# Transformer layer: latent attention with ALiBi, 4-bit gated feed-forward, 16 batches

A Trainium2 kernel in raw Bass, and a series of changes to it. Each change is traced through the code, then its result is given.

The kernel runs 16 batch items through attention and a gated feed-forward block, with step `t` doing attention for item `t` and the output projection and feed-forward for item `t - 1`. Weights are unpacked and split into high and low fp16 halves once in `prepare`; then come `step(0)`, a hardware loop over the middle steps, and two closing steps. The tensor engine fills four `dense` banks, two `score` banks, `psO` and `psSum`; the scalar engine writes high halves, tanh and exp; the vector engine writes low halves, row maxima and norms; GpSimd computes powers and residual sums; the sync engine issues all loads and stores. Output tiles pass through the two halves of `stage`, are stored from there, and are counted on `out0` and `out1`. Ordering between engines is by hand-counted semaphores; within the steps `val` derives most of the thresholds from `COUNTS`.

## The inputs

The reference program's inputs, by name, type and shape:

~~~text
L0_attn_hidden_states: float32 [16, 512, 512]
L0_attn_Wq_down: float32 [384, 512]
L0_attn_Wq_up: float32 [512, 384]
L0_attn_Wkv_down: float32 [128, 512]
L0_attn_k_up: float32 [16, 128, 32]
L0_attn_v_up: float32 [16, 128, 32]
L0_attn_Wo: float32 [512, 512]
L0_ffn_gate_up_packed: int32 [2816, 64]
L0_ffn_gate_up_scales: float16 [4, 2816]
L0_ffn_down_packed: int32 [512, 176]
L0_ffn_down_scales: float16 [11, 512]
~~~

## The kernel

This version passes the check below.

~~~python
from contextlib import ExitStack
import concourse.bass as bass
import numpy as np
from concourse import mybir
B, L, D = 16, 512, 512
H, HD = 16, 32
RQ, RKV = 384, 128
I = 1408
P = 128
NT = L // P
KC = D // P
HG = P // HD
NG = H // HG
MI = I // P
GROUPS = D // P
UNITS = 2 * MI + MI
S_X, S_W, S_WQ, S_W4 = 2.0 ** 4, 2.0 ** 8, 2.0 ** 6, 2.0 ** 6
S_C, S_QK, S_V, S_H = 2.0 ** 4, 2.0 ** 4, 2.0 ** 6, 2.0 ** -8
S_SCORE = S_QK * S_QK
ROW_MAX = 1024.0
FP8_SCALE = 2.0 ** 6
EPS, RMS_EPS = 1e-5, 1e-6
COUNTS = {
    "dense": (0, 18, 52, 52), "free": (0, 18, 52, 52), "hi": (0, 13, 17, 17),
    "mx": (0, 64, 64, 64), "mxfree": (0, 64, 64, 64), "mh": (0, 1, 1, 1), "mrow": (0, 16, 16, 16),
    "st": (0, 64, 64, 64), "exp": (0, 64, 64, 64), "pv": (0, 4, 4, 4), "on": (0, 4, 4, 4),
    "oh": (0, 4, 4, 4), "ol": (0, 4, 4, 4), "stk": (0, 384, 384, 384), "xin": (16, 16, 16, 0),
    "xres": (64, 0, 64, 64), "ln1": (4, 4, 4, 0), "ve": (1, 1, 7, 6), "rs": (1, 1, 7, 6),
    "z2": (0, 0, 4, 4), "add2": (0, 0, 4, 4), "ln3": (0, 0, 4, 4),
    "po": (0, 0, 4, 4), "out0": (0, 0, 32, 32), "out1": (0, 0, 32, 32), "tanh": (0, 0, 11, 11), "hh": (0, 0, 11, 11),
    "hl": (0, 0, 11, 11), "chain": (8, 12, 44, 36),
}
ATT_JOBS = {"P1": 0, "C": 4, "Q": 5, "K": 9, "V": 13, "MT": 17}
BOTH_JOBS = {"P1": 0, "WO": 4, "C": 8, "Q": 9, "K": 13, "V": 17, "X2": 21, "F": 25, "MT": 35, "G": 36, "D": 48}
FFN_JOBS = {"WO": 0, "X2": 4, "F": 8, "D": 30}
F_EARLY = 5
def layer_program(nc, x, wq_down, wq_up_t, wkv_down_t, k_up_t, v_up_t, wo_t, gu_packed, gu_scales,
                  dn_packed, dn_scales, aug_q, aug_k, mask_max, tri, eye32, eye16, eye_big, out):
    f32, f16, bf16 = mybir.dt.float32, mybir.dt.float16, mybir.dt.bfloat16
    i32, fp8 = mybir.dt.int32, mybir.dt.float8e4
    ACT, ALU = mybir.ActivationFunctionType, mybir.AluOpType
    ctx = ExitStack()
    with ctx:
        def sb(name, shape, dt):
            return ctx.enter_context(nc.sbuf_tensor(name, shape, dt))
        wq = sb("wq", [P, 2, KC, D], f16)
        wkv = sb("wkv", [P, 2, KC, RKV], f16)
        kup = sb("kup", [P, 2, D], f16)
        vup = sb("vup", [P, 2, D], f16)
        wo = sb("wo", [P, 2, KC, D], f16)
        wgu = sb("wgu", [P, 2, KC, 2 * I], f16)
        wdn = sb("wdn", [P, 2, MI, D], f16)
        xin = sb("xin", [P, NT, D], f32)
        x1 = sb("x1", [P, NT, D], f32)
        stage = sb("stage", [P, 2, D], f32)
        tb = sb("tb", [P, 2, L], f32)
        rec = sb("rec", [P, L], f32)
        ct = sb("ct", [P, 2, L], f16)
        qst = sb("qst", [P, H, L], f16)
        kst = sb("kst", [P, H, L], f16)
        HT0 = NT * D
        P0 = HT0 + 2 * MI * L // 2
        O0 = P0 + HG * L
        X20 = O0 + 2 * KC * L // 2
        arena = sb("arena", [P, X20 + 2 * KC * L // 2], f32)
        v = arena[:, 0:HT0].rearrange("p (a b) -> p a b", a=NT)
        z = v
        ht = arena[:, HT0:P0].bitcast(f16).rearrange("p (s a b) -> p s a b", s=2, a=MI)
        qk = arena[:, HT0:HT0 + 4 * NG * L // 2].bitcast(f16).rearrange("p (s a b) -> p s a b", s=4, a=NG)
        prob = arena[:, P0:O0].rearrange("p (a b) -> p a b", a=HG)
        xt = arena[:, P0:O0].bitcast(f16).rearrange("p (s a b) -> p s a b", s=2, a=KC)
        ot = arena[:, O0:X20].bitcast(f16).rearrange("p (s a b) -> p s a b", s=2, a=NG)
        xn2 = arena[:, O0:X20].rearrange("p (a b) -> p a b", a=NT)
        x2t = arena[:, X20:X20 + KC * L].bitcast(f16).rearrange("p (s a b) -> p s a b", s=2, a=KC)
        GUW, DNW = 2 * MI * (D // 8), KC * (I // 8)
        W = GUW + DNW
        packed = arena[:, 0:W].bitcast(i32)
        bits1 = arena[:, W:2 * W].bitcast(i32)
        bits2 = arena[:, 2 * W:3 * W].bitcast(i32)
        codes = arena[:, 3 * W:5 * W].bitcast(i32).rearrange("p (e w) -> p e w", e=2)
        codes8 = arena[:, 3 * W:5 * W].bitcast(fp8).rearrange("p (e w) -> p e w", e=2)
        wblk = arena[:, 5 * W:5 * W + 4 * D].rearrange("p (r a b) -> p r a b", r=4, a=4)
        qf = qst[:, :, :].rearrange("p a b -> p (a b)").bitcast(f32)
        kf = kst[:, :, :].rearrange("p a b -> p (a b)").bitcast(f32)
        raw_wqd = qf[:, 0:3 * D].rearrange("p (a b) -> p a b", a=3)
        raw_wqu = qf[:, 3 * D:6 * D].rearrange("p (a b) -> p a b", a=3)
        raw_kup = qf[:, 6 * D:7 * D]
        raw_vup = qf[:, 7 * D:8 * D]
        raw_wkv = kf[:, 0:D].rearrange("p (a b) -> p a b", a=KC)
        raw_wo = kf[:, D:5 * D].rearrange("p (a b) -> p a b", a=KC)
        sc16 = sb("sc16", [P, 2 * MI * GROUPS + KC * MI], f16)
        sc32 = sb("sc32", [P, 2 * MI * GROUPS + KC * MI], f32)
        mmax = sb("mmax", [P, L], bf16)
        tri_sb = sb("tri_sb", [P, P], f16)
        id32 = sb("id32", [P, P], f32)
        id16 = sb("id16", [P, P], f16)
        idbig = sb("idbig", [P, P], f16)
        ones = sb("ones", [P, HD], f32)
        mcol = sb("mcol", [P, H * NT], f32)
        mh = sb("mh", [P, H * NT], f16)
        mrow = sb("mrow", [H * NT, P], f16)
        half = sb("half", [P, NT], f32)
        st6 = {n: sb("st6_" + n, [P, NT, 6], f32) for n in ("ln1", "ln2", "ln3", "lo")}
        mv = {n: sb("mv_" + n, [P, NT, 2], f32) for n in ("ln1", "ln2", "ln3", "lo")}
        ve = {n: sb("ve_" + n, [P, NT], f32) for n in ("ln1", "ln2", "ln3", "lo")}
        rs = {n: sb("rs_" + n, [P, NT], f32) for n in ("ln1", "ln2", "ln3", "lo")}
        def ps(name):
            return ctx.enter_context(nc.psum_tensor(name, [P, 512], f32))
        dense = [ps(f"dense{i}") for i in range(4)]
        score = [ps(f"score{i}") for i in range(2)]
        psO, psSum = ps("psO"), ps("psSum")
        sem = {n: ctx.enter_context(nc.semaphore("s_" + n)) for n in COUNTS}
        s_w = ctx.enter_context(nc.semaphore("s_w"))
        s_w4 = ctx.enter_context(nc.semaphore("s_w4"))
        s_const = ctx.enter_context(nc.semaphore("s_const"))
        s_aug = ctx.enter_context(nc.semaphore("s_aug"))
        s_passed_v = ctx.enter_context(nc.semaphore("s_passed_v"))
        s_passed_t = ctx.enter_context(nc.semaphore("s_passed_t"))
        s_ones = ctx.enter_context(nc.semaphore("s_ones"))
        s_half = ctx.enter_context(nc.semaphore("s_half"))
        s_bits = ctx.enter_context(nc.semaphore("s_bits"))
        s_prep_mm = ctx.enter_context(nc.semaphore("s_prep_mm"))
        s_prep_hi = ctx.enter_context(nc.semaphore("s_prep_hi"))
        s_prep_lo = ctx.enter_context(nc.semaphore("s_prep_lo"))
        s_raw_hi = ctx.enter_context(nc.semaphore("s_raw_hi"))
        s_raw_lo = ctx.enter_context(nc.semaphore("s_raw_lo"))
        s_blk_a = ctx.enter_context(nc.semaphore("s_blk_a"))
        s_blk_v = ctx.enter_context(nc.semaphore("s_blk_v"))
        def val(name, t, k):
            pre, n0, nb, n_last = COUNTS[name]
            if isinstance(t, int) and t == 0:
                return pre + k
            if isinstance(t, int) and t == B:
                return pre + n0 + nb * (B - 2) + n_last + k
            return nb * t + (pre + n0 - nb + k)
        def jobs(t):
            if isinstance(t, int) and t == 0:
                return ATT_JOBS
            return FFN_JOBS if isinstance(t, int) and t == B else BOTH_JOBS
        def job_f(t, m, up):
            j = jobs(t)
            if "G" in j and m >= F_EARLY:
                return j["G"] + 2 * (m - F_EARLY) + up
            return j["F"] + 2 * m + up
        def bank(t, n):
            pre, n0, nb, n_last = COUNTS["dense"]
            start = 0 if isinstance(t, int) and t == 0 else n0
            return (start + n) % 4
        def terms(w, a, n):
            out_ = []
            for c in range(n):
                out_ += [(w(0, c), a(0, c)), (w(0, c), a(1, c)), (w(1, c), a(0, c))]
            return out_
        def block_of(u, g):
            if u < 2 * MI:
                w0, k = (D // 8) * u + 16 * g, GROUPS * u + g
            else:
                m = u - 2 * MI
                w0, k = GUW + (I // 8) * g + 16 * m, 2 * MI * GROUPS + MI * g + m
            return codes8[:, :, 4 * w0:4 * w0 + 64], k
        def unit_dst(u, s):
            if u < 2 * MI:
                return wgu[:, s, :, P * u:P * u + P]
            return wdn[:, s, u - 2 * MI, :].rearrange("p (a b) -> p a b", a=4)
        block = ctx.enter_context(nc.Block())
        @block.tensor
        def _(pe):
            def open_job(t, n):
                if isinstance(t, int) and t == 0 and n < 4:
                    return
                pe.wait_ge(sem["free"], val("free", t, n - 3))
            def products(dst, tt, first=True, last=True):
                for k, (w, a) in enumerate(tt):
                    ins = nc.tensor.matmul(dst, w, a, start=first and k == 0, stop=last and k == len(tt) - 1)
                return ins
            def transposes(t, n, src):
                for i in range(NT):
                    ins = nc.tensor.transpose(dense[bank(t, n)][:, P * i:P * i + P], src(i), id32[:, :])
                ins.then_inc(sem["dense"], 1)
            def prepare():
                pe.wait_ge(s_const, 80)
                pe.wait_ge(s_w, 96)
                for c in range(KC):
                    for r in range(3):
                        ins = nc.tensor.matmul(dense[c][:, :], raw_wqd[:, r, P * c:P * c + P], raw_wqu[:, r, :],
                                               start=r == 0, stop=r == 2)
                    ins.then_inc(s_prep_mm, 1)
                for u in range(UNITS):
                    pe.wait_ge(s_prep_lo, u + 1)
                    pe.wait_ge(s_blk_v if u % 2 else s_blk_a, 4 * (u // 2) + 4)
                    for g in range(4):
                        ins = nc.tensor.transpose(dense[u % 4][:, P * g:P * g + P], wblk[:, u % 4, g, :], id32[:, :])
                    ins.then_inc(s_prep_mm, 1)
                pe.wait_ge(s_prep_lo, KC + UNITS)
                pe.wait_ge(s_raw_lo, 4)
            def step(t, att, ffn, nxt):
                j = jobs(t)
                if att:
                    pe.wait_ge(sem["ln1"], val("ln1", t, 0) if not (isinstance(t, int) and t == 0) else 4)
                    for c in range(KC):
                        open_job(t, j["P1"] + c)
                        transposes(t, j["P1"] + c, lambda i: xin[:, i, P * c:P * c + P])
                if ffn:
                    pe.wait_ge(sem["ol"], val("ol", t, 0))
                    for i in range(NT):
                        open_job(t, j["WO"] + i)
                        products(dense[bank(t, j["WO"] + i)][:, :],
                                 terms(lambda s, c: ot[:, s, c, P * i:P * i + P], lambda s, c: wo[:, s, c, :], KC)
                                 ).then_inc(sem["dense"], 1)
                if att:
                    pe.wait_ge(sem["free"], val("free", t, j["P1"] + 4))
                    open_job(t, j["C"])
                    products(dense[bank(t, j["C"])][:, :],
                             terms(lambda s, c: wkv[:, s, c, :], lambda s, c: xt[:, s, c, :], KC)
                             ).then_inc(sem["dense"], 1)
                    for g in range(NG):
                        open_job(t, j["Q"] + g)
                        products(dense[bank(t, j["Q"] + g)][:, :],
                                 terms(lambda s, c: wq[:, s, c, P * g:P * g + P], lambda s, c: xt[:, s, c, :], KC)
                                 ).then_inc(sem["dense"], 1)
                    pe.wait_ge(sem["free"], val("free", t, j["C"] + 1))
                    for g in range(NG):
                        open_job(t, j["K"] + g)
                        products(dense[bank(t, j["K"] + g)][:, :],
                                 terms(lambda s, c: kup[:, s, P * g:P * g + P], lambda s, c: ct[:, s, :], 1)
                                 ).then_inc(sem["dense"], 1)
                    for i in range(NT):
                        open_job(t, j["V"] + i)
                        products(dense[bank(t, j["V"] + i)][:, :],
                                 terms(lambda s, c: ct[:, s, P * i:P * i + P], lambda s, c: vup[:, s, :], 1)
                                 ).then_inc(sem["dense"], 1)
                if ffn:
                    pe.wait_ge(sem["ln3"], val("ln3", t, 4))
                    for c in range(KC):
                        open_job(t, j["X2"] + c)
                        transposes(t, j["X2"] + c, lambda i: xn2[:, i, P * c:P * c + P])
                    pe.wait_ge(sem["free"], val("free", t, j["X2"] + 4))
                def ffn_up(m, up, a, b):
                    n = job_f(t, m, up)
                    if a == 0:
                        open_job(t, n)
                    col = I * up + P * m
                    tt = terms(lambda s, c: wgu[:, s, c, col:col + P], lambda s, c: x2t[:, s, c, :], KC)
                    ins = products(dense[bank(t, n)][:, :], tt[a:b], a == 0, b == 12)
                    if b == 12:
                        ins.then_inc(sem["dense"], 1)
                def ffn_down(i, part):
                    n = j["D"] + i
                    if part == 0:
                        open_job(t, n)
                    tt = terms(lambda s, m: ht[:, s, m, P * i:P * i + P], lambda s, m: wdn[:, s, m, :], MI)
                    pe.wait_ge(sem["hl"], val("hl", t, 6 if part == 0 else MI))
                    ins = products(dense[bank(t, n)][:, :], tt[:18] if part == 0 else tt[18:], part == 0, part == 1)
                    if part == 1:
                        ins.then_inc(sem["dense"], 1)
                if not att:
                    for m in range(MI):
                        ffn_up(m, 0, 0, 12)
                        ffn_up(m, 1, 0, 12)
                    for i in range(NT):
                        ffn_down(i, 0)
                        ffn_down(i, 1)
                    return
                if isinstance(t, int) and t == 0:
                    pe.wait_ge(s_aug, 32)
                pe.wait_ge(sem["stk"], val("stk", t, 384))
                for h in range(H):
                    for i in range(NT):
                        k = NT * h + i
                        if k >= 2:
                            pe.wait_ge(sem["mxfree"], val("mxfree", t, k - 1))
                        nc.tensor.matmul(score[k % 2][:, 0:P * (i + 1)], qst[0:P - 1, h, P * i:P * i + P],
                                         kst[0:P - 1, h, 0:P * (i + 1)], start=True, stop=True).then_inc(sem["mx"], 1)
                        slot = 2 * h + i // 2
                        if ffn and i % 2 == 1 and slot < 6 * F_EARLY:
                            part = slot % 3
                            ffn_up(slot // 6, slot % 6 // 3, 4 * part, 4 * part + 4)
                pe.wait_ge(sem["mh"], val("mh", t, 1))
                open_job(t, j["MT"])
                pe.sem_inc(s_passed_t, 1)
                nc.tensor.transpose(dense[bank(t, j["MT"])][0:H * NT, 0:P // 2].bitcast(f16), mh[:, :],
                                    id16[:, :]).then_inc(sem["dense"], 1)
                if ffn:
                    ffn_up(F_EARLY, 0, 0, 12)
                    ffn_up(F_EARLY, 1, 0, 12)
                pe.wait_ge(sem["mrow"], val("mrow", t, 16))
                def filler(s, part):
                    if not ffn:
                        return
                    if s < 10:
                        ffn_up(F_EARLY + 1 + s // 2, s % 2, 6 * part, 6 * part + 6)
                    elif part == 0:
                        ffn_down((s - 10) // 2, (s - 10) % 2)
                for s in range(NG * NT):
                    g, kt = s // NT, s % NT
                    wide = L - P * kt
                    for a in range(HG):
                        h, e = HG * g + a, HG * s + a
                        if e >= 2:
                            pe.wait_ge(sem["exp"], val("exp", t, e - 1))
                        nc.tensor.matmul(score[e % 2][:, 0:wide], kst[:, h, P * kt:P * kt + P],
                                         qst[:, h, P * kt:L], start=True, stop=False)
                        nc.tensor.matmul(score[e % 2][:, 0:P], idbig[:, :], tri_sb[:, :],
                                         start=False, stop=True).then_inc(sem["st"], 1)
                        if a % 2 == 1:
                            filler(s, a // 2)
                    pe.wait_ge(sem["exp"], val("exp", t, HG * s + HG))
                    if kt == 0 and g > 0:
                        pe.wait_ge(sem["on"], val("on", t, g))
                    for a in range(HG):
                        nc.tensor.matmul(psO[HD * a:HD * a + HD, P * kt:L], v[:, kt, HD * (HG * g + a):HD * (HG * g + a) + HD],
                                         prob[:, a, 0:wide], start=kt == 0, stop=kt == NT - 1)
                    for a in range(HG):
                        ins = nc.tensor.matmul(psSum[HD * a:HD * a + HD, P * kt:L], ones[:, :],
                                               prob[:, a, 0:wide], start=kt == 0, stop=kt == NT - 1)
                    if kt == NT - 1:
                        ins.then_inc(sem["pv"], 1)
                if ffn:
                    ffn_down(NT - 1, 0)
                    ffn_down(NT - 1, 1)
            prepare()
            step(0, True, False, True)
            with pe.Fori(1, B - 1) as t:
                step(t, True, True, True)
            step(B - 1, True, True, False)
            step(B, False, True, False)
        @block.scalar
        def _(act):
            def prepare():
                act.wait_ge(s_w, 96)
                for n, (dst, src) in enumerate(((kup[:, 0, :], raw_kup), (vup[:, 0, :], raw_vup),
                                                (wkv[:, 0, :, :], raw_wkv), (wo[:, 0, :, :], raw_wo))):
                    nc.scalar.activation(dst, src, ACT.Copy, scale=S_W).then_inc(s_raw_hi, 1)
                def dequantise(u):
                    act.wait_ge(s_bits, 7)
                    if u >= 4:
                        act.wait_ge(s_prep_mm, KC + u - 3)
                    for g in range(4):
                        src, k = block_of(u, g)
                        nc.scalar.activation(wblk[:, u % 4, g, :].rearrange("p (j e) -> p e j", e=2), src, ACT.Copy,
                                             scale=sc32[:, k:k + 1]).then_inc(s_blk_a, 1)
                def high(n, dst, src, scale):
                    act.wait_ge(s_prep_mm, n + 1)
                    nc.scalar.activation(dst, src, ACT.Copy, scale=scale).then_inc(s_prep_hi, 1)
                for c in range(KC):
                    high(c, wq[:, 0, c, :], dense[c][:, :], S_WQ)
                dequantise(0)
                for u in range(UNITS):
                    if u % 2 == 1 and u + 1 < UNITS:
                        dequantise(u + 1)
                    high(KC + u, unit_dst(u, 0), dense[u % 4][:, :].rearrange("p (a b) -> p a b", a=4), 1.0)
            def step(t, att, ffn, nxt):
                j = jobs(t)
                hi = [0]
                def high(n, dst, scale):
                    act.wait_ge(sem["dense"], val("dense", t, n + 1))
                    nc.scalar.activation(dst, dense[bank(t, n)][:, :], ACT.Copy, scale=scale).then_inc(sem["hi"], 1)
                def tanh(m):
                    if m >= 2:
                        act.wait_ge(sem["hl"], val("hl", t, m - 1))
                    n = job_f(t, m, 0)
                    act.wait_ge(sem["dense"], val("dense", t, n + 1))
                    nc.scalar.activation(tb[:, m % 2, :], dense[bank(t, n)][:, :], ACT.Tanh,
                                         scale=0.5 / (S_X * S_W4)).then_inc(sem["tanh"], 1)
                def h_high(m):
                    act.wait_ge(sem["free"], val("free", t, job_f(t, m, 1) + 1))
                    nc.scalar.activation(ht[:, 0, m, :], tb[:, m % 2, :], ACT.Copy,
                                         scale=S_H / (2 * (S_X * S_W4) ** 2)).then_inc(sem["hh"], 1)
                def o_high(g):
                    act.wait_ge(sem["on"], val("on", t, g + 1))
                    nc.scalar.activation(ot[:, 0, g, :], rec[:, :], ACT.Copy).then_inc(sem["oh"], 1)
                if att:
                    for c in range(KC):
                        high(j["P1"] + c, xt[:, 0, c, :], S_X)
                    high(j["C"], ct[:, 0, :], S_C / (S_X * S_W))
                    for g in range(NG):
                        high(j["Q"] + g, qk[:, 0, g, :], HD ** -0.5 * S_QK / (S_X * S_WQ))
                    for g in range(NG):
                        high(j["K"] + g, qk[:, 2, g, :], S_QK / (S_C * S_W))
                if ffn:
                    for c in range(KC):
                        high(j["X2"] + c, x2t[:, 0, c, :], S_X)
                if not att:
                    for m in range(MI):
                        tanh(m)
                        h_high(m)
                    return
                if ffn:
                    for m in range(F_EARLY + 1):
                        tanh(m)
                        h_high(m)
                for s in range(NG * NT):
                    wide = L - P * (s % NT)
                    for a in range(HG):
                        e = HG * s + a
                        act.wait_ge(sem["st"], val("st", t, e + 1))
                        nc.scalar.activation(prob[:, a, 0:wide], score[e % 2][:, 0:wide], ACT.Exp,
                                             scale=1.0 / S_SCORE).then_inc(sem["exp"], 1)
                    if ffn and s % 2 == 0 and s < 10:
                        tanh(F_EARLY + 1 + s // 2)
                    if ffn and s % 2 == 0 and 2 <= s <= 10:
                        h_high(F_EARLY + s // 2)
                    if s % NT == 0 and s > 0:
                        o_high(s // NT - 1)
                o_high(NG - 1)
            prepare()
            step(0, True, False, True)
            with act.Fori(1, B - 1) as t:
                step(t, True, True, True)
            step(B - 1, True, True, False)
            step(B, False, True, False)
        @block.vector
        def _(dve):
            chain = [0]
            def link(t, ins):
                chain[0] += 1
                ins.then_inc(sem["chain"], 1)
            def apart():
                dve.sem_inc(s_passed_v, 1)
            def linked(t):
                dve.wait_ge(sem["chain"], chain[0] if t is None else val("chain", t, chain[0]))
            def moments(t, name, src, tiles):
                for i in tiles:
                    link(t, nc.vector.bn_stats(st6[name][:, i, :], src(i)))
                linked(t)
                apart()
                for i in tiles:
                    link(t, nc.vector.bn_aggr(mv[name][:, i, :], st6[name][:, i, :]))
                linked(t)
            def normalise(name, dst, src, i):
                return nc.vector.tensor_scalar(dst, src, mv[name][:, i, 0:1], rs[name][:, i:i + 1],
                                               ALU.subtract, ALU.mult)
            def prepare():
                nc.vector.memset(ones[:, :], 1.0).then_inc(s_ones, 1)
                nc.vector.memset(half[:, :], -0.5).then_inc(s_half, 1)
                dve.wait_ge(s_w4, 64)
                def bits(ins):
                    ins.then_inc(s_bits, 1)
                ts = nc.vector.tensor_scalar
                bits(ts(bits1, packed, 0x07070707, 2, ALU.bitwise_and, ALU.logical_shift_left))
                bits(ts(bits2, packed, 0x08080808, 4, ALU.bitwise_and, ALU.logical_shift_left))
                dve.wait_ge(s_bits, 2)
                bits(nc.vector.tensor_tensor(codes[:, 0, :], bits1, bits2, ALU.bitwise_or))
                dve.wait_ge(s_bits, 3)
                bits(ts(bits1, packed, 0x70707070, 2, ALU.bitwise_and, ALU.logical_shift_right))
                bits(ts(bits2, packed, -0x7F7F7F80, None, ALU.bitwise_and))
                dve.wait_ge(s_bits, 5)
                bits(nc.vector.tensor_tensor(codes[:, 1, :], bits1, bits2, ALU.bitwise_or))
                bits(ts(sc32[:, :], sc16[:, :], FP8_SCALE * S_W4, None, ALU.mult))
                dve.wait_ge(s_bits, 7)
                def low(n, dst, src, scale, hi):
                    dve.wait_ge(s_prep_hi, n + 1)
                    nc.vector.scalar_tensor_tensor(dst, src, scale, hi, ALU.mult, ALU.subtract).then_inc(s_prep_lo, 1)
                def dequantise(u):
                    if u >= 4:
                        dve.wait_ge(s_prep_mm, KC + u - 3)
                    for g in range(4):
                        src, k = block_of(u, g)
                        nc.vector.tensor_scalar(wblk[:, u % 4, g, :].rearrange("p (j e) -> p e j", e=2), src,
                                                sc32[:, k:k + 1], None, ALU.mult).then_inc(s_blk_v, 1)
                for c in range(KC):
                    low(c, wq[:, 1, c, :], dense[c][:, :], S_WQ, wq[:, 0, c, :])
                for n, (dst, src, hi) in enumerate(((kup[:, 1, :], raw_kup, kup[:, 0, :]),
                                                    (vup[:, 1, :], raw_vup, vup[:, 0, :]),
                                                    (wkv[:, 1, :, :].rearrange("p a b -> p (a b)"), kf[:, 0:D],
                                                     wkv[:, 0, :, :].rearrange("p a b -> p (a b)")),
                                                    (wo[:, 1, :, :].rearrange("p a b -> p (a b)"), kf[:, D:5 * D],
                                                     wo[:, 0, :, :].rearrange("p a b -> p (a b)")))):
                    dve.wait_ge(s_raw_hi, n + 1)
                    nc.vector.scalar_tensor_tensor(dst, src, S_W, hi, ALU.mult, ALU.subtract).then_inc(s_raw_lo, 1)
                dequantise(1)
                for u in range(UNITS):
                    if u % 2 == 0 and u + 3 < UNITS:
                        dequantise(u + 3)
                    low(KC + u, unit_dst(u, 1), dense[u % 4][:, :].rearrange("p (a b) -> p a b", a=4), 1.0,
                        unit_dst(u, 0))
                dve.wait_ge(sem["xin"], 16)
                moments(None, "ln1", lambda i: xin[:, i, :], range(NT))
                nc.vector.tensor_scalar(ve["ln1"][:, :], mv["ln1"][:, :, 1], EPS, None, ALU.add).then_inc(sem["ve"], 1)
                dve.wait_ge(sem["rs"], 1)
                for i in range(NT):
                    normalise("ln1", xin[:, i, :], xin[:, i, :], i).then_inc(sem["ln1"], 1)
            def step(t, att, ffn, nxt):
                j = jobs(t)
                chain[0] = 0
                n_ve = [0]
                his = {"P1": 0, "C": 4, "Q": 5, "K": 9, "X2": 13 if att else 0}
                def low(kind, i, dst, scale, hi):
                    n = j[kind] + i
                    dve.wait_ge(sem["dense"], val("dense", t, n + 1))
                    dve.wait_ge(sem["hi"], val("hi", t, his[kind] + i + 1))
                    nc.vector.scalar_tensor_tensor(dst, dense[bank(t, n)][:, :], scale, hi, ALU.mult,
                                                   ALU.subtract).then_inc(sem["free"], 1)
                def ask_rstd(name):
                    n_ve[0] += 1
                    scale = {"ln1": 1.0, "ln2": (S_V * S_W) ** 2, "ln3": 1.0}[name]
                    nc.vector.tensor_scalar(ve[name][:, :], mv[name][:, :, 1], EPS * scale, None,
                                            ALU.add).then_inc(sem["ve"], 1)
                def gate(m):
                    n = job_f(t, m, 0)
                    dve.wait_ge(sem["tanh"], val("tanh", t, m + 1))
                    nc.vector.scalar_tensor_tensor(tb[:, m % 2, :], tb[:, m % 2, :], 1.0, dense[bank(t, n)][:, :],
                                                   ALU.add, ALU.mult).then_inc(sem["free"], 1)
                def up(m):
                    n = job_f(t, m, 1)
                    dve.wait_ge(sem["dense"], val("dense", t, n + 1))
                    dve.wait_ge(sem["free"], val("free", t, n))
                    nc.vector.tensor_tensor(tb[:, m % 2, :], tb[:, m % 2, :], dense[bank(t, n)][:, :],
                                            ALU.mult).then_inc(sem["free"], 1)
                def h_low(m):
                    dve.wait_ge(sem["hh"], val("hh", t, m + 1))
                    nc.vector.scalar_tensor_tensor(ht[:, 1, m, :], tb[:, m % 2, :], S_H / (2 * (S_X * S_W4) ** 2),
                                                   ht[:, 0, m, :], ALU.mult, ALU.subtract).then_inc(sem["hl"], 1)
                def o_norm(g):
                    if g > 0:
                        dve.wait_ge(sem["ol"], val("ol", t, g))
                    dve.wait_ge(sem["pv"], val("pv", t, g + 1))
                    link(t, nc.vector.reciprocal(rec[:, :], psSum[:, :]))
                    linked(t)
                    nc.vector.tensor_tensor(rec[:, :], rec[:, :], psO[:, :], ALU.mult).then_inc(sem["on"], 1)
                def o_low(g):
                    dve.wait_ge(sem["oh"], val("oh", t, g + 1))
                    nc.vector.tensor_tensor(ot[:, 1, g, :], rec[:, :], ot[:, 0, g, :],
                                            ALU.subtract).then_inc(sem["ol"], 1)
                def out_tile(i):
                    n = j["D"] + i
                    dve.wait_ge(sem["dense"], val("dense", t, n + 1))
                    dve.wait_ge(sem[f"out{i % 2}"], val(f"out{i % 2}", t, 16 * (i // 2)))
                    moments(t, "lo", lambda i: dense[bank(t, n)][:, :], [i])
                    mean, var, q = mv["lo"][:, i, 0:1], mv["lo"][:, i, 1:2], ve["lo"][:, i:i + 1]
                    link(t, nc.vector.tensor_tensor(q, mean, mean, ALU.mult))
                    linked(t)
                    link(t, nc.vector.tensor_scalar(q, q, EPS, EPS * RMS_EPS * (S_H * S_W4) ** 2, ALU.mult, ALU.add))
                    linked(t)
                    n_ve[0] += 1
                    nc.vector.scalar_tensor_tensor(q, var, 1.0 + EPS, q, ALU.mult, ALU.add).then_inc(sem["ve"], 1)
                    dve.wait_ge(sem["rs"], val("rs", t, n_ve[0]))
                    normalise("lo", stage[:, i % 2, :], dense[bank(t, n)][:, :], i).then_inc(sem["free"], 1)
                if att:
                    for c in range(KC):
                        low("P1", c, xt[:, 1, c, :], S_X, xt[:, 0, c, :])
                if ffn:
                    for i in range(NT):
                        n = j["WO"] + i
                        dve.wait_ge(sem["dense"], val("dense", t, n + 1))
                        nc.vector.tensor_copy(z[:, i, :], dense[bank(t, n)][:, :]).then_inc(sem["free"], 1)
                    dve.wait_ge(sem["free"], val("free", t, j["WO"] + 4))
                    moments(t, "ln2", lambda i: z[:, i, :], range(NT))
                    ask_rstd("ln2")
                if att:
                    low("C", 0, ct[:, 1, :], S_C / (S_X * S_W), ct[:, 0, :])
                if ffn:
                    dve.wait_ge(sem["rs"], val("rs", t, 1))
                    for i in range(NT):
                        normalise("ln2", z[:, i, :], z[:, i, :], i).then_inc(sem["z2"], 1)
                if att:
                    for g in range(NG):
                        low("Q", g, qk[:, 1, g, :], HD ** -0.5 * S_QK / (S_X * S_WQ), qk[:, 0, g, :])
                    for g in range(NG):
                        low("K", g, qk[:, 3, g, :], S_QK / (S_C * S_W), qk[:, 2, g, :])
                if ffn:
                    dve.wait_ge(sem["add2"], val("add2", t, 4))
                    moments(t, "ln3", lambda i: x1[:, i, :], range(NT))
                    ask_rstd("ln3")
                if att:
                    for i in range(NT):
                        n = j["V"] + i
                        dve.wait_ge(sem["dense"], val("dense", t, n + 1))
                        nc.vector.tensor_scalar(v[:, i, :], dense[bank(t, n)][:, :], S_V / (S_C * S_W), None,
                                                ALU.mult).then_inc(sem["free"], 1)
                if ffn:
                    dve.wait_ge(sem["rs"], val("rs", t, 2))
                    for i in range(NT):
                        normalise("ln3", xn2[:, i, :], x1[:, i, :], i).then_inc(sem["ln3"], 1)
                    n_ve[0] = 2
                    for c in range(KC):
                        low("X2", c, x2t[:, 1, c, :], S_X, x2t[:, 0, c, :])
                if not att:
                    for m in range(MI):
                        gate(m)
                        up(m)
                        h_low(m)
                    for i in range(NT):
                        out_tile(i)
                    return
                for h in range(H):
                    for i in range(NT):
                        k = NT * h + i
                        dve.wait_ge(sem["mx"], val("mx", t, k + 1))
                        apart()
                        wide = P * (i + 1)
                        nc.vector.tensor_tensor_reduce(out=score[k % 2][:, 0:wide], in0=score[k % 2][:, 0:wide],
                                                       in1=mmax[:, L - wide:L], scale=1.0, scalar=-3e38,
                                                       op0=ALU.add, op1=ALU.max,
                                                       accum_out=mcol[:, k:k + 1]).then_inc(sem["mxfree"], 1)
                    if ffn and h % 3 == 2 and h // 3 < F_EARLY:
                        gate(h // 3)
                    if ffn and h % 3 == 0 and h > 0:
                        up(h // 3 - 1)
                    if ffn and h % 3 == 1 and h > 1:
                        h_low((h - 4) // 3)
                dve.wait_ge(sem["mxfree"], val("mxfree", t, H * NT))
                nc.vector.tensor_scalar(mh[:, :], mcol[:, :], -1.0 / ROW_MAX, None, ALU.mult).then_inc(sem["mh"], 1)
                n = j["MT"]
                dve.wait_ge(sem["dense"], val("dense", t, n + 1))
                nc.vector.tensor_copy(mrow[:, :], dense[bank(t, n)][0:H * NT, 0:P // 2].bitcast(f16)
                                      ).then_inc(sem["free"], 1)
                if ffn:
                    h_low(F_EARLY - 1)
                    gate(F_EARLY)
                    up(F_EARLY)
                for s in range(NG * NT):
                    if s % NT == 0 and s > 0:
                        o_norm(s // NT - 1)
                    if ffn and s % 2 == 1 and 3 <= s <= 11:
                        h_low(F_EARLY + 1 + (s - 3) // 2)
                    if ffn and s == 0:
                        h_low(F_EARLY)
                    if ffn and s % 2 == 1 and s <= 9:
                        gate(F_EARLY + 1 + (s - 1) // 2)
                    if ffn and s % 2 == 0 and 2 <= s <= 10:
                        up(F_EARLY + 1 + (s - 2) // 2)
                    if s % NT == 1 and s > 1:
                        o_low(s // NT - 1)
                    if nxt and s == 3:
                        dve.wait_ge(sem["xin"], val("xin", t, 16))
                        moments(t, "ln1", lambda i: xin[:, i, :], range(NT))
                        ask_rstd("ln1")
                    if nxt and s == 5:
                        dve.wait_ge(sem["rs"], val("rs", t, n_ve[0]))
                        for i in range(NT):
                            normalise("ln1", xin[:, i, :], xin[:, i, :], i).then_inc(sem["ln1"], 1)
                    if ffn and s in (12, 14):
                        out_tile((s - 12) // 2)
                o_norm(NG - 1)
                if ffn:
                    out_tile(2)
                o_low(NG - 1)
                if ffn:
                    out_tile(3)
            prepare()
            step(0, True, False, True)
            with dve.Fori(1, B - 1) as t:
                step(t, True, True, True)
            step(B - 1, True, True, False)
            step(B, False, True, False)
        @block.gpsimd
        def _(pool):
            def power(t, name, k, i0=0, i1=NT):
                pool.wait_ge(sem["ve"], k if t is None else val("ve", t, k))
                nc.gpsimd.tensor_tensor(rs[name][:, i0:i1], ve[name][:, i0:i1], half[:, 0:i1 - i0],
                                        ALU.pow).then_inc(sem["rs"], 1)
            def step(t, att, ffn, nxt):
                k = 0
                if ffn:
                    power(t, "ln2", 1)
                    pool.wait_ge(sem["xres"], val("xres", t, 0))
                    for i in range(NT):
                        pool.wait_ge(sem["z2"], val("z2", t, i + 1))
                        nc.gpsimd.tensor_tensor(x1[:, i, :], x1[:, i, :], z[:, i, :], ALU.add).then_inc(sem["add2"], 1)
                    power(t, "ln3", 2)
                    k = 2
                if nxt:
                    power(t, "ln1", k + 1)
                    k += 1
                if ffn:
                    for i in range(NT):
                        power(t, "lo", k + i + 1, i, i + 1)
                        pool.wait_ge(sem["free"], val("free", t, jobs(t)["D"] + i + 1))
                        nc.gpsimd.tensor_tensor(stage[:, i % 2, :], stage[:, i % 2, :], x1[:, i, :],
                                                ALU.add).then_inc(sem["po"], 1)
            pool.wait_ge(s_half, 1)
            power(None, "ln1", 1)
            step(0, True, False, True)
            with pool.Fori(1, B - 1) as t:
                step(t, True, True, True)
            step(B - 1, True, True, False)
            step(B, False, True, False)
        @block.sync
        def _(sp):
            rows = lambda a: a.rearrange("(i p) d -> p i d", p=P)
            def step(t, att, ffn, nxt):
                j = jobs(t)
                if nxt:
                    sp.wait_ge(sem["dense"], val("dense", t, j["P1"] + 4))
                    sp.dma_start(xin[:, :, :], rows(x[t + 1, :, :])).then_inc(sem["xin"], 16)
                if att:
                    for last, hi, dst, slots in ((j["Q"] + 4, 0, qst, (0, 1, 0)), (j["K"] + 4, 2, kst, (0, 0, 1))):
                        sp.wait_ge(sem["free"], val("free", t, last))
                        for slot, s in enumerate(slots):
                            for a in range(HG):
                                sp.dma_start(
                                    dst[HD * slot:HD * slot + HD, :, :].rearrange("p (g a) l -> p g a l", a=HG)[:, :, a, :],
                                    qk[HD * a:HD * a + HD, hi + s, :, :]).then_inc(sem["stk"], 16)
                    sp.wait_ge(sem["free"], val("free", t, j["MT"] + 1))
                    sp.dma_start(qst[P - 1:P, :, :].rearrange("p h (i q) -> p (h i) q", q=P),
                                 mrow[:, :]).then_inc(sem["mrow"], 16)
                if ffn:
                    for i in range(NT):
                        sp.wait_ge(sem["po"], val("po", t, i + 1))
                        sp.dma_start(out[t - 1, P * i:P * i + P, :], stage[:, i % 2, :]).then_inc(sem[f"out{i % 2}"], 16)
                        if att:
                            sp.dma_start(x1[:, i, :], x[t, P * i:P * i + P, :]).then_inc(sem["xres"], 16)
            sp.dma_start(raw_wqd, wq_down.rearrange("(r p) d -> p r d", p=P)).then_inc(s_w, 16)
            sp.dma_start(raw_wqu, wq_up_t.rearrange("(r p) d -> p r d", p=P)).then_inc(s_w, 16)
            sp.dma_start(qf[:, 6 * D:8 * D].rearrange("p (a b) -> p a b", a=2)[:, 0, :], k_up_t).then_inc(s_w, 16)
            sp.dma_start(qf[:, 6 * D:8 * D].rearrange("p (a b) -> p a b", a=2)[:, 1, :], v_up_t).then_inc(s_w, 16)
            sp.dma_start(raw_wkv, wkv_down_t.rearrange("(r p) d -> p r d", p=P)).then_inc(s_w, 16)
            sp.dma_start(raw_wo, wo_t.rearrange("(r p) d -> p r d", p=P)).then_inc(s_w, 16)
            for k, (dst, src) in enumerate((
                    (packed[:, 0:GUW].rearrange("p (u w) -> p u w", w=D // 8), gu_packed.rearrange("(u p) w -> p u w", p=P)),
                    (packed[:, GUW:W].rearrange("p (u w) -> p u w", w=I // 8), dn_packed.rearrange("(u p) w -> p u w", p=P)),
                    (sc16[:, 0:2 * MI * GROUPS].rearrange("p (u g) -> p u g", g=GROUPS), gu_scales.rearrange("(u p) g -> p u g", p=P)),
                    (sc16[:, 2 * MI * GROUPS:].rearrange("p (u g) -> p u g", g=MI), dn_scales.rearrange("(u p) g -> p u g", p=P)))):
                sp.dma_start(dst, src).then_inc(s_w4, 16)
            for dst, src in ((mmax, mask_max), (tri_sb, tri), (id32, eye32), (id16, eye16), (idbig, eye_big)):
                sp.dma_start(dst[:, :], src).then_inc(s_const, 16)
            sp.dma_start(xin[:, :, :], rows(x[0, :, :])).then_inc(sem["xin"], 16)
            for i in range(NT):
                sp.dma_start(x1[:, i, :], x[0, P * i:P * i + P, :]).then_inc(sem["xres"], 16)
            sp.wait_ge(s_prep_lo, KC)
            sp.wait_ge(s_raw_lo, 4)
            sp.dma_start(qst[96:P - 1, :, :], aug_q[0:HD - 1, :, :]).then_inc(s_aug, 16)
            sp.dma_start(kst[96:P, :, :], aug_k).then_inc(s_aug, 16)
            step(0, True, False, True)
            with sp.Fori(1, B - 1) as t:
                step(t, True, True, True)
            step(B - 1, True, True, False)
            step(B, False, True, False)
            sp.wait_ge(sem["out0"], 32 * B)
            sp.wait_ge(sem["out1"], 32 * B)
def constants():
    import ml_dtypes
    slopes = np.array([(2.0 ** (-2.0 ** (-(np.log2(H) - 3)))) ** i for i in range(1, H + 1)], np.float32)
    aug_q = np.zeros((HD, H, L), np.float16)
    aug_k = np.zeros((HD, H, L), np.float16)
    pos = np.arange(L, dtype=np.float16)
    left = slopes.astype(np.float64) * S_SCORE
    for n in range(3):
        part = left.astype(np.float16)
        left = left - part
        aug_q[2 * n] = part[:, None]
        aug_k[2 * n] = pos[None]
        aug_q[2 * n + 1] = -pos[None]
        aug_k[2 * n + 1] = part[:, None]
    aug_k[HD - 1] = ROW_MAX
    p, c = np.arange(P)[:, None], np.arange(L)[None]
    mask_max = np.where(c - (L - P) > p, -1e30, 0.0).astype(ml_dtypes.bfloat16)
    tri = np.where(np.arange(P)[None] < p, -60000.0, 0.0).astype(np.float16)
    eye = np.eye(P)
    return {"aug_q": aug_q, "aug_k": aug_k, "mask_max": mask_max, "tri": tri,
            "eye32": eye.astype(np.float32), "eye16": eye.astype(np.float16), "eye_big": (1024 * eye).astype(np.float16)}
def kernel(L0_attn_hidden_states, L0_attn_Wq_down, L0_attn_Wq_up, L0_attn_Wkv_down, L0_attn_k_up, L0_attn_v_up,
           L0_attn_Wo, L0_ffn_gate_up_packed, L0_ffn_gate_up_scales, L0_ffn_down_packed, L0_ffn_down_scales):
    import concourse.bacc as bacc
    from concourse.bass_utils import run_bass_kernel_spmd
    a = np.asarray
    arrays = {
        "x": a(L0_attn_hidden_states),
        "wq_down": a(L0_attn_Wq_down), "wq_up_t": a(L0_attn_Wq_up).T, "wkv_down_t": a(L0_attn_Wkv_down).T,
        "k_up_t": a(L0_attn_k_up).transpose(1, 0, 2).reshape(RKV, D),
        "v_up_t": a(L0_attn_v_up).transpose(1, 0, 2).reshape(RKV, D),
        "wo_t": a(L0_attn_Wo).T,
        "gu_packed": a(L0_ffn_gate_up_packed), "gu_scales": a(L0_ffn_gate_up_scales).T,
        "dn_packed": a(L0_ffn_down_packed), "dn_scales": a(L0_ffn_down_scales).T,
        **constants(),
    }
    arrays = {n: np.ascontiguousarray(v) for n, v in arrays.items()}
    nc = bacc.Bacc("TRN2", target_bir_lowering=False, num_devices=1)
    aps = {n: nc.dram_tensor(n, v.shape, mybir.dt.from_np(v.dtype), kind="ExternalInput").ap() for n, v in arrays.items()}
    out = nc.dram_tensor("out", (B, L, D), mybir.dt.float32, kind="ExternalOutput").ap()
    nc.disable_value_cache = True
    layer_program(nc, *aps.values(), out)
    r = run_bass_kernel_spmd(nc, [arrays], core_ids=[0])
    return r.results[0]["out"]
~~~

## The check

Each version is built for the chip and then run in the instruction-level simulator with its race detector on. The run must end, and the outputs must be finite and agree with the reference within bounds. A version can fail by a data race (a PSUM bank conflict among them), a semaphore race, a deadlock, NaN or inf, wrong values, a read of memory that it has not written, or a refusal by the build. The simulator fills memory that was never written with NaN and refuses most reads of bytes that still belong to an earlier tile.

## Change 1, to the kernel above

~~~diff
--- before.py
+++ after.py
@@ -178,7 +178,7 @@
                     ins = nc.tensor.transpose(dense[bank(t, n)][:, P * i:P * i + P], src(i), id32[:, :])
                 ins.then_inc(sem["dense"], 1)
             def prepare():
-                pe.wait_ge(s_const, 80)
+                pe.wait_ge(s_const, 64)
                 pe.wait_ge(s_w, 96)
                 for c in range(KC):
                     for r in range(3):
~~~

The change lowers the tensor engine's wait on `s_const` in `prepare` from 80 to 64, while the sync engine still issues five constant loads of 16 each. Two things are to be checked: whether `s_const` at 64 guarantees that `id32`, `id16`, `idbig` and `tri_sb` are complete when the tensor engine reads them, and whether the vector engine's reads of `mmax` are ordered after its load.

The sync engine issues `mmax`, `tri_sb`, `id32`, `id16` and `idbig` back to back, each with `.then_inc(s_const, 16)`, for a total of 80. Each covers 128 partitions, so 16 DMA engines add 1 apiece as they finish. The Trainium skill, page "DMA: Bandwidth & Descriptors", states that when DMAs in flight share a semaphore, a later one's early completions can fill the count of an earlier one. A value of 64 is reached by the first four loads in full, but also by 13 + 13 + 13 + 13 + 12 over all five. The wait therefore stands for no definite set of loads, and the transposes of `wblk` with `id32` may follow an unfinished load. `pe.wait_ge(s_const, 64)` is a semaphore race.

The vector engine has no wait on `s_const`. Its `tensor_tensor_reduce` reads `mmax` after a wait on `mx`, which the tensor engine raises behind its own `s_const` wait. At 80 the `s_const` wait in that chain covers the load of `mmax`; at 64 it does not.

Verdict: it fails with a semaphore race.

Result: the version failed with a semaphore race.

~~~text
SemaphoreRace: PE (I-53) waits for semaphore $131 s_const >= 64, which can be met by SP (I-8304) (incremented it to 16), SP (I-8305) (incremented it to 32), SP (I-8306) (incremented it to 48), SP (I-8307) (incremented it to 64) and also by SP (I-8305) (incremented it to 32), SP (I-8306) (incremented it to 48), SP (I-8307) (incremented it to 64), SP (I-8308) (incremented it to 80): on hardware the wait may pass after either.
~~~

## Change 2, to the kernel above

~~~diff
--- before.py
+++ after.py
@@ -27,7 +27,7 @@
     "oh": (0, 4, 4, 4), "ol": (0, 4, 4, 4), "stk": (0, 384, 384, 384), "xin": (16, 16, 16, 0),
     "xres": (64, 0, 64, 64), "ln1": (4, 4, 4, 0), "ve": (1, 1, 7, 6), "rs": (1, 1, 7, 6),
     "z2": (0, 0, 4, 4), "add2": (0, 0, 4, 4), "ln3": (0, 0, 4, 4),
-    "po": (0, 0, 4, 4), "out0": (0, 0, 32, 32), "out1": (0, 0, 32, 32), "tanh": (0, 0, 11, 11), "hh": (0, 0, 11, 11),
+    "po": (0, 0, 4, 4), "out0": (16, 0, 32, 32), "out1": (16, 0, 32, 32), "tanh": (0, 0, 11, 11), "hh": (0, 0, 11, 11),
     "hl": (0, 0, 11, 11), "chain": (8, 12, 44, 36),
 }
 ATT_JOBS = {"P1": 0, "C": 4, "Q": 5, "K": 9, "V": 13, "MT": 17}
@@ -35,7 +35,7 @@
 FFN_JOBS = {"WO": 0, "X2": 4, "F": 8, "D": 30}
 F_EARLY = 5
 def layer_program(nc, x, wq_down, wq_up_t, wkv_down_t, k_up_t, v_up_t, wo_t, gu_packed, gu_scales,
-                  dn_packed, dn_scales, aug_q, aug_k, mask_max, tri, eye32, eye16, eye_big, out):
+                  dn_packed, dn_scales, aug_q, aug_k, tri, eye32, eye16, eye_big, out):
     f32, f16, bf16 = mybir.dt.float32, mybir.dt.float16, mybir.dt.bfloat16
     i32, fp8 = mybir.dt.int32, mybir.dt.float8e4
     ACT, ALU = mybir.ActivationFunctionType, mybir.AluOpType
@@ -116,6 +116,7 @@
         s_aug = ctx.enter_context(nc.semaphore("s_aug"))
         s_passed_v = ctx.enter_context(nc.semaphore("s_passed_v"))
         s_passed_t = ctx.enter_context(nc.semaphore("s_passed_t"))
+        s_mask = ctx.enter_context(nc.semaphore("s_mask"))
         s_ones = ctx.enter_context(nc.semaphore("s_ones"))
         s_half = ctx.enter_context(nc.semaphore("s_half"))
         s_bits = ctx.enter_context(nc.semaphore("s_bits"))
@@ -178,7 +179,7 @@
                     ins = nc.tensor.transpose(dense[bank(t, n)][:, P * i:P * i + P], src(i), id32[:, :])
                 ins.then_inc(sem["dense"], 1)
             def prepare():
-                pe.wait_ge(s_const, 80)
+                pe.wait_ge(s_const, 64)
                 pe.wait_ge(s_w, 96)
                 for c in range(KC):
                     for r in range(3):
@@ -669,6 +670,10 @@
                         pool.wait_ge(sem["free"], val("free", t, jobs(t)["D"] + i + 1))
                         nc.gpsimd.tensor_tensor(stage[:, i % 2, :], stage[:, i % 2, :], x1[:, i, :],
                                                 ALU.add).then_inc(sem["po"], 1)
+            nc.gpsimd.memset(mmax[:, :], 0.0).then_inc(s_mask, 1)
+            pool.wait_ge(s_mask, 1)
+            nc.gpsimd.affine_select(out=mmax[:, :], in_=mmax[:, :], compare_op=ALU.is_ge, fill=-1e30, base=L - P,
+                                    pattern=[[-1, L]], channel_multiplier=1).then_inc(s_mask, 1)
             pool.wait_ge(s_half, 1)
             power(None, "ln1", 1)
             step(0, True, False, True)
@@ -701,6 +706,8 @@
                         sp.dma_start(out[t - 1, P * i:P * i + P, :], stage[:, i % 2, :]).then_inc(sem[f"out{i % 2}"], 16)
                         if att:
                             sp.dma_start(x1[:, i, :], x[t, P * i:P * i + P, :]).then_inc(sem["xres"], 16)
+            sp.sem_inc(sem["out0"], 16)
+            sp.sem_inc(sem["out1"], 16)
             sp.dma_start(raw_wqd, wq_down.rearrange("(r p) d -> p r d", p=P)).then_inc(s_w, 16)
             sp.dma_start(raw_wqu, wq_up_t.rearrange("(r p) d -> p r d", p=P)).then_inc(s_w, 16)
             sp.dma_start(qf[:, 6 * D:8 * D].rearrange("p (a b) -> p a b", a=2)[:, 0, :], k_up_t).then_inc(s_w, 16)
@@ -713,7 +720,7 @@
                     (sc16[:, 0:2 * MI * GROUPS].rearrange("p (u g) -> p u g", g=GROUPS), gu_scales.rearrange("(u p) g -> p u g", p=P)),
                     (sc16[:, 2 * MI * GROUPS:].rearrange("p (u g) -> p u g", g=MI), dn_scales.rearrange("(u p) g -> p u g", p=P)))):
                 sp.dma_start(dst, src).then_inc(s_w4, 16)
-            for dst, src in ((mmax, mask_max), (tri_sb, tri), (id32, eye32), (id16, eye16), (idbig, eye_big)):
+            for dst, src in ((tri_sb, tri), (id32, eye32), (id16, eye16), (idbig, eye_big)):
                 sp.dma_start(dst[:, :], src).then_inc(s_const, 16)
             sp.dma_start(xin[:, :, :], rows(x[0, :, :])).then_inc(sem["xin"], 16)
             for i in range(NT):
@@ -727,10 +734,9 @@
                 step(t, True, True, True)
             step(B - 1, True, True, False)
             step(B, False, True, False)
-            sp.wait_ge(sem["out0"], 32 * B)
-            sp.wait_ge(sem["out1"], 32 * B)
+            sp.wait_ge(sem["out0"], 16 + 32 * B)
+            sp.wait_ge(sem["out1"], 16 + 32 * B)
 def constants():
-    import ml_dtypes
     slopes = np.array([(2.0 ** (-2.0 ** (-(np.log2(H) - 3)))) ** i for i in range(1, H + 1)], np.float32)
     aug_q = np.zeros((HD, H, L), np.float16)
     aug_k = np.zeros((HD, H, L), np.float16)
@@ -744,11 +750,9 @@
         aug_q[2 * n + 1] = -pos[None]
         aug_k[2 * n + 1] = part[:, None]
     aug_k[HD - 1] = ROW_MAX
-    p, c = np.arange(P)[:, None], np.arange(L)[None]
-    mask_max = np.where(c - (L - P) > p, -1e30, 0.0).astype(ml_dtypes.bfloat16)
-    tri = np.where(np.arange(P)[None] < p, -60000.0, 0.0).astype(np.float16)
+    tri = np.where(np.arange(P)[None] < np.arange(P)[:, None], -60000.0, 0.0).astype(np.float16)
     eye = np.eye(P)
-    return {"aug_q": aug_q, "aug_k": aug_k, "mask_max": mask_max, "tri": tri,
+    return {"aug_q": aug_q, "aug_k": aug_k, "tri": tri,
             "eye32": eye.astype(np.float32), "eye16": eye.astype(np.float16), "eye_big": (1024 * eye).astype(np.float16)}
 def kernel(L0_attn_hidden_states, L0_attn_Wq_down, L0_attn_Wq_up, L0_attn_Wkv_down, L0_attn_k_up, L0_attn_v_up,
            L0_attn_Wo, L0_ffn_gate_up_packed, L0_ffn_gate_up_scales, L0_ffn_down_packed, L0_ffn_down_scales):
~~~

The change builds `mmax` on GpSimd with `memset` and `affine_select` instead of loading `mask_max`, and shifts the counts of `out0` and `out1` by 16. Two things are to be checked: whether the `affine_select` produces the mask that `mask_max` held, and whether every `tensor_tensor_reduce` that reads `mmax` is ordered after GpSimd's last write to it.

`memset` writes 0.0 to `mmax` and raises `s_mask` to 1, and `pool.wait_ge(s_mask, 1)` holds the `affine_select` until then. With `base=L - P`, `pattern=[[-1, L]]` and `channel_multiplier=1`, the tested value at partition p and column c is 384 + p - c. `ALU.is_ge` keeps 0.0 where it is at least 0, and `fill=-1e30` lands where c - 384 > p, the condition of the old `np.where`.

Next in GpSimd's program, after the wait on `s_half`, comes `power(None, "ln1", 1)` over all 128 partitions, raising `rs` to 1. The Trainium skill, page "GPSIMD Engine Reference", states that a core starts an instruction after finishing its share of the previous one, and that completion needs all eight cores. So `rs` at 1 implies a finished `affine_select`. The vector engine passes `dve.wait_ge(sem["rs"], 1)` in `prepare`, ahead of every `tensor_tensor_reduce`.

Four loads remain on `s_const`, matching 64. On `out0` and `out1` the `sem_inc`, the thresholds and the closing waits all move by 16, ending at 528 = 16 + 512.

Verdict: it passes the check.

Result: the version passed the check.

## Change 3, to the kernel above

~~~diff
--- before.py
+++ after.py
@@ -27,7 +27,7 @@
     "oh": (0, 4, 4, 4), "ol": (0, 4, 4, 4), "stk": (0, 384, 384, 384), "xin": (16, 16, 16, 0),
     "xres": (64, 0, 64, 64), "ln1": (4, 4, 4, 0), "ve": (1, 1, 7, 6), "rs": (1, 1, 7, 6),
     "z2": (0, 0, 4, 4), "add2": (0, 0, 4, 4), "ln3": (0, 0, 4, 4),
-    "po": (0, 0, 4, 4), "out0": (0, 0, 32, 32), "out1": (0, 0, 32, 32), "tanh": (0, 0, 11, 11), "hh": (0, 0, 11, 11),
+    "po": (0, 0, 4, 4), "out0": (16, 0, 32, 32), "out1": (16, 0, 32, 32), "tanh": (0, 0, 11, 11), "hh": (0, 0, 11, 11),
     "hl": (0, 0, 11, 11), "chain": (8, 12, 44, 36),
 }
 ATT_JOBS = {"P1": 0, "C": 4, "Q": 5, "K": 9, "V": 13, "MT": 17}
~~~

The change sets the first `COUNTS` entry of `out0` and `out1` from 0 to 16 and alters nothing else. Two things are to be checked: whether each wait on `out0` and `out1` in `out_tile` can be met by increments that do not themselves depend on that wait, and whether the closing waits for `32 * B` agree with the total that the stores produce.

With `"out0": (16, 0, 32, 32)`, `val` at `t` = 1 gives 32 + (16 + 0 - 32 + 0) = 16 for tile 0. Only the stores in the sync engine's `step` raise `out0`, it starts at 0, and the first store from that half is the one for this very tile.

That store stands behind `sp.wait_ge(sem["po"], val("po", t, i + 1))`, a threshold of 1. GpSimd raises `po` after its add for tile 0, which follows `power(t, "lo", k + i + 1, i, i + 1)` with `k` = 3, waiting for `ve` at 7 + (1 + 1 - 7 + 4) = 6. By then `ve` is 5: one from `prepare`, one from step 0, and `ln2`, `ln3` and `ln1` of step 1. The sixth is issued inside `out_tile(0)`, after the wait on `out0`. The vector engine waits for the sync engine, which waits for GpSimd, which waits for the vector engine: a deadlock.

The closing waits agree with the stores, 16 steps × 2 × 16 = 512 = `32 * B`, but the program never gets there.

Verdict: it deadlocks.

Result: the version deadlocked.

~~~text
DeadlockException: Deadlock detected!
simulate(): machine quiescent with 16 timeline(s) still parked — deadlock:
  Core 0: PL waits for DVE, DVE waits for SP, SP waits for PL.
  The program has branches, so an instruction said to be still to come may never run.
  Core 0: PL is stuck at I-8187 (TensorTensor, kernel.py:651): s_ve (Sem117) is 5 and must be >= 6. DVE I-6280 (TensorScalarPtr, kernel.py:497) adds 1 on each pass of its loop, and DVE is stuck in that loop at I-7296; 18 more instructions would add to it.
  Core 0: DVE is stuck at I-7296 (BNStats, kernel.py:424): s_out0 (Sem123) is 0 and must be >= 16. SP I-8412 (DMACopy, kernel.py:701) would add 16, but comes 1 instruction 
~~~

## Change 4, to the kernel above

~~~diff
--- before.py
+++ after.py
@@ -27,7 +27,7 @@
     "oh": (0, 4, 4, 4), "ol": (0, 4, 4, 4), "stk": (0, 384, 384, 384), "xin": (16, 16, 16, 0),
     "xres": (64, 0, 64, 64), "ln1": (4, 4, 4, 0), "ve": (1, 1, 7, 6), "rs": (1, 1, 7, 6),
     "z2": (0, 0, 4, 4), "add2": (0, 0, 4, 4), "ln3": (0, 0, 4, 4),
-    "po": (0, 0, 4, 4), "out0": (0, 0, 32, 32), "out1": (0, 0, 32, 32), "tanh": (0, 0, 11, 11), "hh": (0, 0, 11, 11),
+    "po": (0, 0, 4, 4), "out0": (16, 0, 32, 32), "out1": (16, 0, 32, 32), "tanh": (0, 0, 11, 11), "hh": (0, 0, 11, 11),
     "hl": (0, 0, 11, 11), "chain": (8, 12, 44, 36),
 }
 ATT_JOBS = {"P1": 0, "C": 4, "Q": 5, "K": 9, "V": 13, "MT": 17}
@@ -701,6 +701,8 @@
                         sp.dma_start(out[t - 1, P * i:P * i + P, :], stage[:, i % 2, :]).then_inc(sem[f"out{i % 2}"], 16)
                         if att:
                             sp.dma_start(x1[:, i, :], x[t, P * i:P * i + P, :]).then_inc(sem["xres"], 16)
+            sp.sem_inc(sem["out0"], 16)
+            sp.sem_inc(sem["out1"], 16)
             sp.dma_start(raw_wqd, wq_down.rearrange("(r p) d -> p r d", p=P)).then_inc(s_w, 16)
             sp.dma_start(raw_wqu, wq_up_t.rearrange("(r p) d -> p r d", p=P)).then_inc(s_w, 16)
             sp.dma_start(qf[:, 6 * D:8 * D].rearrange("p (a b) -> p a b", a=2)[:, 0, :], k_up_t).then_inc(s_w, 16)
@@ -727,8 +729,8 @@
                 step(t, True, True, True)
             step(B - 1, True, True, False)
             step(B, False, True, False)
-            sp.wait_ge(sem["out0"], 32 * B)
-            sp.wait_ge(sem["out1"], 32 * B)
+            sp.wait_ge(sem["out0"], 16 + 32 * B)
+            sp.wait_ge(sem["out1"], 16 + 32 * B)
 def constants():
     import ml_dtypes
     slopes = np.array([(2.0 ** (-2.0 ** (-(np.log2(H) - 3)))) ** i for i in range(1, H + 1)], np.float32)
~~~

The change starts `out0` and `out1` at 16 through `sp.sem_inc`, and adds 16 to their `COUNTS` entries and to the closing waits. Two things are to be checked: whether `sp.sem_inc` may raise a semaphore that DMA completions later increment, and whether every wait on `out0` and `out1` still stands for the same number of finished stores from `stage`.

`sp.sem_inc` raises `out0` and `out1` to 16 as the sync engine's first instructions, waiting on nothing, and afterwards only the stores raise them, by 16 each. The Trainium skill, page "DMA: Bandwidth & Descriptors", asks for 0 at a semaphore's first DMA use; it also describes each completion as a +1 per engine, an addition. Here the start is a fixed 16, so the value is 16 plus 16 per finished store. A half has one store in flight at a time, because the next write of that half stands behind the wait in `out_tile`, so partial counts of two stores cannot mix.

At `t` = 1 the thresholds are 16 for tiles 0 and 1, which the `sem_inc` alone meets, and 32 for tiles 2 and 3, which need one store. At a general step tile 0 asks for 16 + 32(t - 1), that is 2(t - 1) stores. At `t` = B tile 2 asks for 512, that is 31 stores. The closing `16 + 32 * B` is 528, reached only by all 32 stores, so each wait keeps its meaning.

Verdict: it passes the check.

Result: the version passed the check.
